# A change to a kernel

A Trainium2 kernel in raw Bass. Each change is traced through the code before it is run; then its result is given, and at the end why.

## The inputs

From the reference program:

~~~python
kernel_name = 'mk_macaron_d1_jaxref_r8_6f883d'
~~~

The reference program's inputs, by name, type and shape:

~~~text
L0_attn_x: float32 [8, 512, 128]
L0_attn_W_dq: float32 [64, 128]
L0_attn_W_uq: float32 [128, 64]
L0_attn_W_dkv: float32 [64, 128]
L0_attn_W_uk: float32 [128, 64]
L0_attn_W_uv: float32 [128, 64]
L0_attn_W_o: float32 [128, 128]
L0_ffn_wqkv: float32 [2, 128, 1536]
L0_ffn_q_scale: float32 [2, 64]
L0_ffn_k_scale: float32 [2, 64]
L0_ffn_wo: float32 [2, 512, 128]
L0_ffn_ln_g: float32 [2, 128]
L0_ffn_ln_b: float32 [2, 128]
L0_ffn_w1: float32 [2, 128, 682]
L0_ffn_b1: float32 [2, 682]
L0_ffn_w2: float32 [2, 341, 128]
L0_ffn_b2: float32 [2, 128]
~~~

## The kernel

This version passes the check below. Parts that the changes do not touch are left out, as marked.

~~~python
from contextlib import ExitStack
import numpy as np
import concourse.bass as bass
from concourse import mybir
F32 = mybir.dt.float32
F32R = mybir.dt.float32r
BF16 = mybir.dt.bfloat16
ALU = mybir.AluOpType
ACT = mybir.ActivationFunctionType
AX_X = mybir.AxisListType.X
P = 128
W = 64
# ... lines 13 to 44 left out
def macaron(nc, x, W_dq, W_uq, W_dkv, W_uk, W_uv, W_o, wqkv, q_scale, k_scale, wo, ln_g, ln_b,
# ... lines 46 to 58 left out
    with top:
# ... lines 60 to 69 left out
        BK = [PAIR[i // 2][:, i % 2, :] for i in range(8)]
# ... lines 71 to 99 left out
        SQ = sb("SQ", [P, 4, 2, T])
# ... lines 101 to 111 left out
        HIGH, LOW = SQ[:, 0:2, :, :], SQ[:, 2:4, :, :]
# ... lines 113 to 127 left out
        with ExitStack() as scope:
# ... lines 129 to 150 left out
            with nc.Block() as block:
# ... lines 152 to 194 left out
                def _(act):
# ... lines 196 to 203 left out
                    for l in range(DEPTH):
                        for c in range(4):
                            nc.scalar.activation(halves(wqkv_h, l, c, True).bitcast(F32R), halves(wqkv_raw, l, c, False), ACT.Copy)
                        last = nc.scalar.activation(wqkv_h[:, l, 2 * NH * DH:].bitcast(F32R), wqkv_raw[:, l, 2 * NH * DH:], ACT.Copy)
                    last.then_inc(high, 1)
                    act.wait_ge(folded, DEPTH)
                    nc.scalar.activation(w1_h[:, :, :].bitcast(F32R), w1g[:, :, :], ACT.Copy).then_inc(high, 1)
# ... lines 211 to 307 left out
        def put_batch(sp, S, b):
            sp.wait_ge(S["ql_ok"], b + 1)
            put_rows(sp, S, b, 0, 0, HIGH[:, 0, b % 2, :])
            put_rows(sp, S, b, 0, 1, HIGH[:, 0, b % 2, :])
            put_rows(sp, S, b, 0, 2, LOW[:, 0, b % 2, :])
            sp.wait_ge(S["kl_ok"], b + 1)
            put_rows(sp, S, b, 1, 0, HIGH[:, 1, b % 2, :])
            put_rows(sp, S, b, 1, 1, LOW[:, 1, b % 2, :])
            put_rows(sp, S, b, 1, 2, HIGH[:, 1, b % 2, :])
# ... lines 317 to 321 left out
        def ffn_phase(load, store, used, attention=False):
            with ExitStack() as scope:
# ... lines 324 to 348 left out
                A, qs_in, ks_in = attention_sems()
# ... lines 350 to 353 left out
                with nc.Block() as block:
                    @block.sync
                    def _(sp):
# ... lines 357 to 370 left out
                        def values(u):
# ... lines 372 to 399 left out
                        def attention_loads():
                            sp.wait_ge(S["ad_ok"], 4 * NU)
                            sp.dma_start(fold3.rearrange("p s e -> p (s e)"), folded_d).then_inc(A["fold_in"], 16)
                        def attention_rows():
                            sp.wait_ge(A["rows_ok"], 1)
                            for e in range(2):
                                put_rows(sp, A, e, 0, 3, LAST[:, 0, :])
                                put_rows(sp, A, e, 1, 3, LAST[:, 1, :])
                            put_batch(sp, A, 0)
# ... lines 409 to 413 left out
                        def run(task, u, *args):
                            if live(u):
                                task(u, *args)
                        for n in range(-3, NU + 4):
# ... lines 418 to 422 left out
                            run(values, n - 1)
# ... lines 424 to 430 left out
                    def _(pe):
# ... lines 432 to 456 left out
                        def values(u, t, k):
# ... lines 458 to 500 left out
                                                 CB[:, :, :].rearrange("p a b -> p (a b)").bitcast(F32R), start=False, stop=True,
                                                 skip_group_check=True).then_inc(S["ca_in"], 1)
                        def sums(u, g, k):
                            pe.wait_ge(S["ex_ok"], 8 * u + 4 * g + 4)
                            claim(k, "dn_ok", 2 * u + g + 1)
                            for i in range(4):
                                last = nc.tensor.matmul(BK[k][32 * i:32 * i + 32, :], ones32[:, :], PT[:, g, i, :],
                                                        start=True, stop=True, skip_group_check=True)
                            last.then_inc(S["dd_in"], 1)
                        def attend(u, j, k):
                            pe.wait_ge(S["ex_ok"], 8 * u + 4 * (j // 2) + 4)
                            pe.wait_ge(S["v1_ok"], 32 * (u + 1))
                            claim(k, "ot_ok", 4 * u + j + 1)
                            for w in range(T // W):
                                for e in range(2):
                                    h = 2 * j + e
                                    last = nc.tensor.matmul(BK[k][e * W:(e + 1) * W, w * W:(w + 1) * W],
                                                            (V1, V0)[w % 2][:, w // 2, h * DH:(h + 1) * DH],
                                                            PT[:, j // 2, h % 4, w * W:(w + 1) * W],
                                                            start=True, stop=True, skip_group_check=True)
                            last.then_inc(S["pv_in"], 1)
                        def join(u, k):
                            pe.wait_ge(S["ot_ok"], 4 * (u + 1))
                            claim(k, "z1_ok", u + 1)
                            for j in range(CH):
                                last = nc.tensor.matmul(BK[k][:, :], wo_s[:, u // NB, j, :], OT[:, j, :],
                                                        start=(j == 0), stop=(j == CH - 1))
                            last.then_inc(S["wo_in"], 1)
                        def center(u, k):
                            pe.wait_ge(S["z1_ok"], u + 1)
                            claim(k, "s2_ok", u + 1)
                            nc.tensor.matmul(BK[k][:, :], cent, Z[:, u % NB, 0:T], start=True,
                                             stop=True).then_inc(S["dt_in"], 1)
                        def variance(u, k):
                            pe.wait_ge(S["s2_ok"], u + 1)
                            claim(k, "vv_ok", u + 1)
                            for t in range(NT):
                                last = nc.tensor.matmul(BK[k][32 * t:32 * t + 32, 0:P], mean32[:, :],
                                                        SQ2[:, t * P:(t + 1) * P], start=True, stop=True,
                                                        skip_group_check=True)
                            last.then_inc(S["var_in"], 1)
                        def hidden(u, e, c, k):
                            l = u // NB
                            pe.wait_ge(S["hnl_ok"], u + 1)
                            claim(k, ("glu_ok", "ge_ok")[e], 3 * u + c + 1)
                            o = e * HID + c * HC
                            for n, (w, h) in enumerate(((w1_h, HNH), (w1_h, HNL), (w1_l, HNH))):
                                last = nc.tensor.matmul(BK[k][0:HCS[c], :], w[:, l, o:o + HCS[c]].bitcast(F32R),
                                                        h[:, :].bitcast(F32R), start=(n == 0), stop=(n == 2))
                            last.then_inc(S[("w1a_in", "w1g_in")[e]], 1)
                        def outward(u, k):
                            pe.wait_ge(S["glu_ok"], 3 * (u + 1))
                            claim(k, "z2_ok", u + 1)
                            for c in range(3):
                                last = nc.tensor.matmul(BK[k][:, :], w2_s[0:HCS[c], u // NB, c, :], GL[0:HCS[c], c, :],
                                                        start=(c == 0), stop=(c == 2))
                            last.then_inc(S["w2_in"], 1)
                        def back(u, k):
                            b = u - NB
                            if b < 0:
                                return
                            pe.wait_ge(S["z2_ok"], u + 1)
                            claim(k, "x_ok", b + 1)
                            for t in range(NT):
                                last = pe.transpose(BK[k][:, t * P:(t + 1) * P], U[:, t, :], ident)
                            last.then_inc(S["zT_in"], 1)
                        def run(task, u, *args):
                            if live(u):
                                task(u, *args)
                        def attention_tokens():
                            pe.wait_ge(A["u_ok"], NT)
                            pe.wait_ge(*readers[5])
                            readers[5] = (A["xt_ok"], 1)
                            for t in range(NT):
                                last = pe.transpose(BK[5][:, t * P:(t + 1) * P], UF[:, t, :], ident)
                            last.then_inc(A["xt_in"], 1)
                        def attention_rows():
                            pe.wait_ge(A["xl_ok"], 1)
                            pe.wait_ge(A["fl_ok"], 1)
                            pe.wait_ge(S["ex_ok"], 8 * NU)
                            for e, ready in ((0, "q_in"), (1, "k_in")):
                                for n, (w, h) in enumerate(((fold_h, XTH), (fold_h, XTL), (fold_l, XTH))):
                                    last = nc.tensor.matmul(BK[1 + e][:, :], w[:, e, :].bitcast(F32R), h[:, 0, :].bitcast(F32R),
                                                            start=(n == 0), stop=(n == 2))
                                last.then_inc(A[ready], 1)
                        pe.wait_ge(S["preset"], PRESETS)
                        for n in range(-3, NU + 4):
                            run(add_max, n - 2, 1)
                            run(norms, n - 1, 7)
                            run(attend, n - 2, 0, 6)
                            run(sums, n - 2, 1, 4)
                            run(back, n - 4, 7)
# ... lines 593 to 608 stand in the diff
                                attention_tokens()
                            run(center, n - 2, 6)
                            run(project, n, 1)
                            run(hidden, n - 3, 1, 2, 7)
                            run(variance, n - 2, 6)
                            run(turn_max, n - 1, 0, 7)
                            run(hidden, n - 3, 0, 0, 6)
                            run(add_max, n - 1, 0)
                            run(hidden, n - 3, 0, 1, 7)
                            run(hidden, n - 3, 0, 2, 6)
                            run(project, n, 2)
                            run(scores, n - 1, 1)
                            run(sums, n - 1, 0, 7)
                            run(project, n, 3)
                            run(turn_max, n - 1, 1, 7)
                            run(outward, n - 3, 6)
                    @block.scalar
                    def _(act):
                        chain = [0]
                        def link(ins):
                            chain[0] += 1
                            ins.then_inc(S["ach"], 1)
                            act.wait_ge(S["ach"], chain[0])
                        def high(u):
                            b = u % NB
                            if u < NB:
                                act.wait_ge(S["z0_ok"], u + 1)
                            else:
                                act.wait_ge(S["z2_ok"], u - NB + 1)
                            if u >= 1:
                                act.wait_ge(S["v_in"], 4 * u)
                                act.wait_ge(S["pr_in"], 4 * u)
                            nc.scalar.activation(HTH[:, :].bitcast(F32R), Z[:, b, 0:T], ACT.Copy).then_inc(S["hth_ok"], 1)
                        def square_a(u, m):
                            act.wait_ge(S["pr_in"], 4 * u + m + 1)
                            if u >= 1:
                                act.wait_ge(S["ss_in"], u)
                            nc.scalar.activation(SQ[:, m, 0, :], BK[4][:, :], ACT.Square).then_inc(S["sa_ok"], 1)
                        def square_b(u, m):
                            act.wait_ge(S["nb_ok"], 4 * u + m + 1)
                            if u >= 1:
                                act.wait_ge(S["ss_in"], u)
                            nc.scalar.activation(SQ[:, m, 1, :], BK[5][:, :], ACT.Square).then_inc(S["sb_ok"], 1)
                        def values(u, t, k):
                            act.wait_ge(S["v_in"], 4 * u + t + 1)
                            if u >= 1:
                                act.wait_ge(S["pv_in"], 4 * u)
                            nc.scalar.activation(V0[:, t, :], BK[k][:, :], ACT.Copy).then_inc(S["ve_ok"], 1)
                        def norms(u):
                            act.wait_ge(S["cl_ok"], u + 1)
                            if u >= 1:
                                for m in range(4):
                                    act.wait_ge(S[f"r_in{m}"], 64 * u)
                            link(nc.scalar.activation(RN[:, :], VN[:, :], ACT.Ln))
                            nc.scalar.activation(RN[:, :], RN[:, :], ACT.Exp, scale=-0.5).then_inc(S["rl_ok"], 1)
                        def softmax_exp(u, g):
                            if u >= 1:
                                act.wait_ge(S["pv_in"], 4 * (u - 1) + 2 * g + 2)
                                act.wait_ge(S["dd_in"], 2 * (u - 1) + g + 1)
                            for i in range(4):
                                act.wait_ge(S["ca_in"], 8 * u + 4 * g + i + 1)
                                nc.scalar.activation(PT[:, g, i, :], BK[i][:, :], ACT.Exp).then_inc(S["ex_ok"], 1)
                        def sums(u, g, k):
                            n = 2 * u + g
                            act.wait_ge(S["dd_in"], n + 1)
                            if n >= 1:
                                act.wait_ge(S["d_out"], 16 * n)
                            nc.scalar.activation(DR[:, :], BK[k][:, :], ACT.Ln).then_inc(S["dn_ok"], 1)
                            act.wait_ge(S["dn_ok"], n + 1)
                            nc.scalar.activation(DR[:, :], DR[:, :], ACT.Exp, scale=-1.0).then_inc(S["dl_ok"], 1)
                        def square_c(u, k):
                            act.wait_ge(S["dt_in"], u + 1)
                            if u >= 1:
                                act.wait_ge(S["hnl_ok"], u)
                                act.wait_ge(S["var_in"], u)
                            nc.scalar.activation(DC[:, :], BK[k][:, :], ACT.Copy)
                            nc.scalar.activation(SQ2[:, :], BK[k][:, :], ACT.Square).then_inc(S["s2_ok"], 1)
                        def variance(u):
                            act.wait_ge(S["vv_ok"], u + 1)
                            if u >= 1:
                                act.wait_ge(S["rv_out"], 16 * u)
                            link(nc.scalar.activation(RV[:, :], VV[:, :], ACT.Ln))
                            nc.scalar.activation(RV[:, :], RV[:, :], ACT.Exp, scale=-0.5).then_inc(S["vl_ok"], 1)
                        def high_hidden(u):
                            act.wait_ge(S["hn_ok"], u + 1)
                            if u >= 1:
                                act.wait_ge(S["w1g_in"], 3 * u)
                                act.wait_ge(S["w1a_in"], 3 * u)
                            nc.scalar.activation(HNH[:, :].bitcast(F32R), DC[:, :], ACT.Copy).then_inc(S["hnh_ok"], 1)
                        def gate(u, c, k):
                            act.wait_ge(S["w1g_in"], 3 * u + c + 1)
                            if u >= 1:
                                act.wait_ge(S["w2_in"], u)
                            nc.scalar.activation(GL[0:HCS[c], c, :], BK[k][0:HCS[c], :], ACT.Gelu,
                                                 bias=b1_s[0:HCS[c], u // NB, 1, c:c + 1]).then_inc(S["ge_ok"], 1)
                            if c == 2:
                                nc.scalar.preload_act_table_set("natural_log_exp_and_others")
                        def run(task, u, *args):
                            if live(u):
                                task(u, *args)
                        def attention_tokens():
                            act.wait_ge(A["fold_in"], 16)
                            act.wait_ge(S["ca_in"], 8 * NU)
                            nc.scalar.activation(fold_h.bitcast(F32R), fold3[:, 0:2, :], ACT.Copy).then_inc(A["fh_ok"], 1)
                        def attention_high():
                            act.wait_ge(A["xt_ok"], 1)
                            act.wait_ge(S["v_in"], 4 * NU)
                            act.wait_ge(S["pr_in"], 4 * NU)
                            nc.scalar.activation(XTH[:, 0, :].bitcast(F32R), XT[:, 0, :], ACT.Copy).then_inc(A["xh_ok"], 1)
                        def attention_rows():
                            act.wait_ge(S["ss_in"], NU)
                            for e, ready, done in ((0, "q_in", "qh_ok"), (1, "k_in", "kh_ok")):
                                act.wait_ge(A[ready], 1)
                                nc.scalar.activation(HIGH[:, e, 0, :].bitcast(F32R), BK[1 + e][:, :], ACT.Copy).then_inc(A[done], 1)
                        nc.scalar.preload_act_table_set("natural_log_exp_and_others")
                        for n in range(-3, NU + 4):
                            run(high_hidden, n - 3)
                            run(square_b, n - 1, 3)
                            run(softmax_exp, n - 2, 1)
                            run(norms, n - 1)
                            run(sums, n - 2, 1, 4)
                            if attention and n == NU + 1:
                                attention_tokens()
                            run(gate, n - 3, 0, 5)
                            if attention and n == NU + 1:
# ... lines 734 to 742 stand in the diff
                            run(square_c, n - 2, 6)
                            run(square_a, n, 1)
                            run(gate, n - 3, 2, 7)
                            run(square_b, n, 1)
                            run(variance, n - 2)
                            run(softmax_exp, n - 1, 0)
                            if attention and n == NU:
                                attention_high()
                            run(square_a, n, 2)
                            run(square_b, n, 2)
                            run(sums, n - 1, 0, 7)
                            run(square_a, n, 3)
                    @block.vector
                    def _(dve):
                        chain = [0]
                        def link(ins):
                            chain[0] += 1
                            ins.then_inc(S["dch"], 1)
                            dve.wait_ge(S["dch"], chain[0])
                        def statistics(u):
                            if u >= NB:
                                return
                            if load:
                                dve.wait_ge(x_in[u], 16)
                            for t in range(NT):
                                norm_stats(dve, S, u * NT + t)
                        def tokens(u):
                            if u >= NB:
                                return
                            if u >= 1:
                                dve.wait_ge(S["uT_in"], u)
                            for t in range(NT):
                                norm_apply(dve, S, u * NT + t, U[:, t, :])
                        def arrive(u, k):
                            if u >= NB:
                                return
                            dve.wait_ge(S["uT_in"], u + 1)
                            nc.vector.tensor_copy(Z[0:W, u, 0:T], BK[k][0:W, :])
                            nc.vector.tensor_copy(Z[W:P, u, 1:T + 1], BK[k][W:P, :]).then_inc(S["z0_ok"], 1)
                        def rotate(u, m, z):
                            l, e = u // NB, m % 2
                            q = cols[:, 6 + 4 * e + 2 * l + z:7 + 4 * e + 2 * l + z]
                            if z == 1:
                                dve.wait_ge(S["pr_in"], 4 * u + m + 1)
                                if 4 * u + m >= 1:
                                    dve.wait_ge(S["ad_ok"], 4 * u + m)
                            else:
                                dve.wait_ge(S["sa_ok"], 4 * u + m + 1)
                            o = 2 * (1 - z)
                            nc.vector.scalar_tensor_tensor(
                                out=TP[:, o:o + 2, :], in0=BK[4 + z][:, :].unsqueeze(1).to_broadcast([P, 2, T]), scalar=q,
                                in1=tab[:, e, :, :], op0=ALU.mult, op1=ALU.mult).then_inc(S[("na_ok", "nb_ok")[z]], 1)
                        def clamp(u, k):
                            dve.wait_ge(S["ss_in"], u + 1)
                            nc.vector.tensor_scalar(VN[:, :], BK[k][:, :], 1e-24, float(2 ** RS2), ALU.max,
                                                    ALU.mult).then_inc(S["cl_ok"], 1)
                        def norms(u):
                            dve.wait_ge(S["rl_ok"], u + 1)
                            link(nc.vector.scalar_tensor_tensor(out=NT_[:, :], in0=RN[:, :], scalar=-0.5, in1=RN[:, :],
                                                                op0=ALU.mult, op1=ALU.mult))
                            link(nc.vector.tensor_tensor(NT_[:, :], NT_[:, :], VN[:, :], ALU.mult))
                            nc.vector.scalar_tensor_tensor(out=RN[:, :], in0=NT_[:, :], scalar=1.5, in1=RN[:, :],
                                                           op0=ALU.add, op1=ALU.mult).then_inc(S["nw_ok"], 1)
                        def maxima(u, g):
                            n = 2 * u + g
                            dve.wait_ge(S["s_in"], n + 1)
                            if n >= 1:
                                dve.wait_ge(S["mt_in"], n)
                            for i in range(4):
                                last = nc.vector.tensor_reduce(MX[:, i, :], BK[i][:, :].rearrange("p (a b) -> p a b", b=32),
                                                               AX_X, ALU.max, apply_transpose=True)
                            last.then_inc(S["mx_ok"], 1)
                        def spread_max(u, g, k):
                            n = 2 * u + g
                            dve.wait_ge(S["mt_in"], n + 1)
                            link(nc.vector.tensor_reduce(CT[:, :], BK[k][0:64, 0:P].rearrange("p (a i) -> p i a", a=4),
                                                         AX_X, ALU.max, negate=True))
                            if n >= 1:
                                dve.wait_ge(S["ca_in"], 4 * n)
                            nc.vector.tensor_tensor(CB[:, :, :].bitcast(F32R), CT[:, :].unsqueeze(1).to_broadcast([64, 16, 32]),
                                                    place[:, :].unsqueeze(2).to_broadcast([64, 16, 32]),
                                                    ALU.mult).then_inc(S["cb_ok"], 1)
                        def attended(u, j, k):
                            dve.wait_ge(S["pv_in"], 4 * u + j + 1)
                            dve.wait_ge(S[("d0_in", "d1_in")[j // 2]], 32 * (u + 1))
                            nc.vector.tensor_tensor(OT[:, j, :], BK[k][:, :], OT[:, j, :], ALU.mult).then_inc(S["ot_ok"], 1)
                        def residual(u, k):
                            b = u % NB
                            dve.wait_ge(S["wo_in"], u + 1)
                            nc.vector.tensor_tensor(Z[0:W, b, 0:T], BK[k][0:W, :], Z[0:W, b, 0:T], ALU.add)
                            nc.vector.tensor_tensor(Z[W:P, b, 1:T + 1], BK[k][W:P, :], Z[W:P, b, 1:T + 1],
                                                    ALU.add).then_inc(S["z1_ok"], 1)
                        def add_eps(u, k):
                            dve.wait_ge(S["var_in"], u + 1)
                            nc.vector.tensor_scalar(VV[:, :], BK[k][:, 0:P], EPS, None, ALU.add).then_inc(S["vv_ok"], 1)
                        def variance(u):
                            dve.wait_ge(S["vl_ok"], u + 1)
                            link(nc.vector.scalar_tensor_tensor(out=VT_[:, :], in0=RV[:, :], scalar=-0.5, in1=RV[:, :],
                                                                op0=ALU.mult, op1=ALU.mult))
                            link(nc.vector.tensor_tensor(VT_[:, :], VT_[:, :], VV[:, :], ALU.mult))
                            nc.vector.scalar_tensor_tensor(out=RV[:, :], in0=VT_[:, :], scalar=1.5, in1=RV[:, :],
                                                           op0=ALU.add, op1=ALU.mult).then_inc(S["vn_ok"], 1)
                        def gated(u, c, k):
                            h_ = HCS[c]
                            dve.wait_ge(S["w1a_in"], 3 * u + c + 1)
                            dve.wait_ge(S["ge_ok"], 3 * u + c + 1)
                            nc.vector.scalar_tensor_tensor(
                                out=GL[0:h_, c, :], in0=BK[k][0:h_, :], scalar=b1_s[0:h_, u // NB, 0, c:c + 1],
                                in1=GL[0:h_, c, :], op0=ALU.add, op1=ALU.mult).then_inc(S["glu_ok"], 1)
                        def outward(u, k):
                            l, b = divmod(u, NB)
                            bias = cols[:, 4 + l:5 + l]
                            dve.wait_ge(S["w2_in"], u + 1)
                            if l == DEPTH - 1:
                                if b >= 1:
                                    dve.wait_ge(S["zT_in"], b)
                                lower, upper = U[0:W, :, :], U[W:P, :, :]
                                lower = lower.rearrange("p t c -> p (t c)")
                                upper = upper.rearrange("p t c -> p (t c)")
                            else:
                                lower, upper = Z[0:W, b, 0:T], Z[W:P, b, 1:T + 1]
                            nc.vector.scalar_tensor_tensor(out=lower, in0=BK[k][0:W, :], scalar=bias[0:W, :],
                                                           in1=Z[0:W, b, 0:T], op0=ALU.add, op1=ALU.add)
                            nc.vector.scalar_tensor_tensor(out=upper, in0=BK[k][W:P, :], scalar=bias[W:P, :],
                                                           in1=Z[W:P, b, 1:T + 1], op0=ALU.add,
                                                           op1=ALU.add).then_inc(S["z2_ok"], 1)
                        def back(u, k):
                            b = u - NB
                            if b < 0:
                                return
                            dve.wait_ge(S["zT_in"], b + 1)
                            xs = X[:, b * NT:(b + 1) * NT, :]
                            nc.vector.scalar_tensor_tensor(out=xs, in0=BK[k][:, :].rearrange("p (t c) -> p t c", t=NT),
                                                           scalar=0.5, in1=xs, op0=ALU.mult,
                                                           op1=ALU.add).then_inc(S["x_ok"], 1)
                        def run(task, u, *args):
                            if live(u):
                                task(u, *args)
                        def attention_norm(b):
                            if b == 0:
                                dve.wait_ge(S["ss_in"], NU)
                            for t in range(NT):
                                norm_apply(dve, A, b * NT + t, (UF[:, t, :], UM[:, 1, t, :])[b])
                        def attention_statistics(b):
                            dve.wait_ge(S["x_ok"], b + 1)
                            for t in range(NT):
                                norm_stats(dve, A, b * NT + t)
                        def attention_tokens():
                            dve.wait_ge(S["s_in"], 2 * NU - 1)
                            dve.wait_ge(A["xt_in"], 1)
                            nc.vector.tensor_copy(XT[:, 0, :], BK[5][:, :]).then_inc(A["xt_ok"], 1)
                        def attention_last():
                            dve.wait_ge(S["ad_ok"], 4 * NU)
                            nc.vector.memset(LAST[:, 0, :], 0.0)
                            nc.vector.tensor_copy(LAST[:, 1, :], one_row.to_broadcast([P, T])).then_inc(A["rows_ok"], 1)
                        def attention_low():
                            dve.wait_ge(A["xh_ok"], 1)
                            nc.vector.tensor_tensor(XTL[:, 0, :].bitcast(F32R), XT[:, 0, :], XTH[:, 0, :],
                                                    ALU.subtract).then_inc(A["xl_ok"], 1)
                        def attention_rows():
                            for e, ready, done in ((0, "qh_ok", "ql_ok"), (1, "kh_ok", "kl_ok")):
                                dve.wait_ge(A[ready], 1)
                                nc.vector.tensor_tensor(LOW[:, e, 0, :].bitcast(F32R), BK[1 + e][:, :], HIGH[:, e, 0, :],
                                                        ALU.subtract).then_inc(A[done], 1)
                        for n in range(-3, NU + 4):
                            if attention and n == NU:
                                attention_norm(0)
                            run(rotate, n, 0, 1)
                            run(rotate, n, 0, 0)
                            run(maxima, n - 1, 0)
                            if attention and n == NU:
                                attention_tokens()
                            run(rotate, n, 1, 1)
                            run(add_eps, n - 2, 6)
                            run(spread_max, n - 1, 0, 7)
                            run(gated, n - 3, 0, 6)
                            run(rotate, n, 1, 0)
                            run(variance, n - 2)
                            run(gated, n - 3, 1, 7)
                            run(gated, n - 3, 2, 6)
                            run(rotate, n, 2, 1)
                            run(rotate, n, 2, 0)
                            run(maxima, n - 1, 1)
                            run(rotate, n, 3, 1)
                            run(spread_max, n - 1, 1, 7)
                            if attention and n == NU:
                                attention_low()
                                attention_last()
                            run(rotate, n, 3, 0)
                            run(outward, n - 3, 6)
                            run(tokens, n + 1)
                            run(clamp, n, 7)
                            run(arrive, n + 1, 7)
                            run(attended, n - 1, 0, 6)
# ... lines 937 to 944 stand in the diff
                            if attention and n == NU:
                                attention_rows()
                            run(residual, n - 1, 7)
                            if attention and n == NU:
                                attention_statistics(1)
                            if attention and n == NU + 1:
                                attention_norm(1)
                    @block.gpsimd
                    def _(pool):
                        nc.gpsimd.memset(Z[W:P, :, 0:1], 0.0).then_inc(S["preset"], 1)
                        pool.wait_ge(S["preset"], 1)
                        nc.gpsimd.tensor_tensor(V1[W:P, 0, :].bitcast(F32R), tab[W:P, 0, 0, :], tab[W:P, 0, 0, :], ALU.subtract).then_inc(S["preset"], 1)
                        pool.wait_ge(S["preset"], 2)
                        def tokens(u):
                            if u < NB:
                                norm_rstd(pool, S, u)
                        def low(u):
                            pool.wait_ge(S["hth_ok"], u + 1)
                            nc.gpsimd.tensor_tensor(HTL[:, :].bitcast(F32R), Z[:, u % NB, 0:T], HTH[:, :],
                                                    ALU.subtract).then_inc(S["htl_ok"], 1)
                        def rotate(u, m):
                            pool.wait_ge(S["na_ok"], 4 * u + m + 1)
                            pool.wait_ge(S["nb_ok"], 4 * u + m + 1)
                            if u >= 1:
                                pool.wait_ge(S["s_in"], 2 * (u - 1) + m // 2 + 1)
                            nc.gpsimd.tensor_tensor(QK[:, m, 0, :], TP[:, 2, :], TP[:, 1, :], ALU.subtract)
                            nc.gpsimd.tensor_tensor(QK[:, m, 1, :], TP[:, 0, :], TP[:, 3, :], ALU.add).then_inc(S["ad_ok"], 1)
                        def norms(u, m):
                            pool.wait_ge(S["ad_ok"], 4 * u + m + 1)
                            pool.wait_ge(S[f"r_in{m}"], 64 * (u + 1))
                            nc.gpsimd.tensor_tensor(QK[:, m, :, :], QK[:, m, :, :],
                                                    RB[:, m, :].unsqueeze(1).to_broadcast([P, 2, T]),
                                                    ALU.mult).then_inc(S["nr_ok"], 1)
                        def hidden(u):
                            pool.wait_ge(S["s2_ok"], u + 1)
                            pool.wait_ge(S["rb_in"], 16 * (u + 1))
                            nc.gpsimd.tensor_tensor(DC[:, :], DC[:, :], RB2[:, :], ALU.mult).then_inc(S["hn_ok"], 1)
                        def attention_fold():
                            pool.wait_ge(A["fh_ok"], 1)
                            nc.gpsimd.tensor_tensor(fold_l.bitcast(F32R), fold3[:, 0:2, :], fold_h,
                                                    ALU.subtract).then_inc(A["fl_ok"], 1)
                        def low_hidden(u):
                            pool.wait_ge(S["hnh_ok"], u + 1)
                            nc.gpsimd.tensor_tensor(HNL[:, :].bitcast(F32R), DC[:, :], HNH[:, :],
                                                    ALU.subtract).then_inc(S["hnl_ok"], 1)
                        def run(task, u, *args):
                            if live(u):
                                task(u, *args)
                        for n in range(-3, NU + 4):
                            run(rotate, n - 1, 2)
                            run(hidden, n - 3)
                            run(tokens, n)
                            run(low_hidden, n - 3)
                            if attention and n == NU + 1:
                                attention_fold()
                                norm_rstd(pool, A, 1)
                            run(rotate, n - 1, 3)
                            run(norms, n - 1, 0)
                            run(low, n)
                            run(norms, n - 1, 1)
                            if attention and n == NU:
                                norm_rstd(pool, A, 0)
                            run(norms, n - 1, 2)
                            run(rotate, n, 0)
                            run(norms, n - 1, 3)
                            run(rotate, n, 1)
                stack.pop()
                phase[0] += 1
                return list(S.values()) + x_in
        def mla_phase(used):
            with ExitStack() as scope:
                stack.append(scope)
                ALLG = NB * GROUPS
                FILLS = [((3, 0),), ((2, 0), (0, 3 * P)), ((1, 0),)]
                DIAG = [(3 * P, T), (2 * P, T), (P, 2 * P)]
                FILLS_T = [((0, 0),), ((3, 0), (1, P)), ((2, 0),)]
                DIAG_T = [(0, P), (0, 2 * P), (0, P)]
                WIDTH_T = [T, T, 2 * P]
                AT_T = {j: n * T + o for n, fill in enumerate(FILLS_T) for j, o in fill}
# ... lines 1024 to 1058 left out
                with nc.Block() as block:
# ... lines 1060 to 1079 left out
                    def _(pe):
# ... lines 1081 to 1091 left out
                        def values(b):
# ... lines 1093 to 1162 left out
                        def attend(G, j):
# ... lines 1164 to 1181 left out
                        for m in range(STEPS):
# ... lines 1183 to 1191 left out
                            if m == FIRST_V:
                                values(0)
                            if batch_at(m, V_AT):
                                values(batch_at(m, V_AT))
# ... lines 1196 to 1199 left out
                            for j in PV_LAG:
                                g = group_at(m, PV_LAG[j])
                                if g is not None:
                                    attend(g, j)
# ... lines 1204 to 1207 left out
                    def _(act):
                        def values(b):
# ... lines 1210 to 1212 left out
                            nc.scalar.activation(VL[:, b % 2, :, :, 0:DG],
                                                 BK[B_PREP][:, :].rearrange("p (t h d) -> p t h d", t=NT, h=NG),
                                                 ACT.Copy).then_inc(S["vl_ok"], 1)
                        def high_q(b):
# ... lines 1217 to 1219 left out
                            nc.scalar.activation(HIGH[:, 0, b % 2, :].bitcast(F32R), BK[B_PREP][:, :],
                                                 ACT.Copy).then_inc(S["qh_ok"], 1)
                        def high_k(b):
                            act.wait_ge(S["k_in"], b + 1)
                            nc.scalar.activation(HIGH[:, 1, b % 2, :].bitcast(F32R), BK[B_PREP][:, :],
                                                 ACT.Copy).then_inc(S["kh_ok"], 1)
# ... lines 1226 to 1233 left out
                        def turn_out(G):
# ... lines 1235 to 1237 left out
                            nc.scalar.activation(OTL[:, :], BK[B_O][:, :], ACT.Copy).then_inc(S["ot_ok"], 1)
                        def high_x(b):
# ... lines 1240 to 1242 left out
                            nc.scalar.activation(XTH[:, b % 2, :].bitcast(F32R), XT[:, b % 2, :],
                                                 ACT.Copy).then_inc(S["xh_ok"], 1)
                        for m in range(STEPS):
                            G, r = divmod(m, UN)
                            if m == FIRST_VL:
                                values(0)
                            if batch_at(m, VL_AT):
                                values(batch_at(m, VL_AT))
# ... lines 1251 to 1262 left out
                    def _(dve):
# ... lines 1264 to 1279 left out
                        def low_rows(b, s, high, low):
                            dve.wait_ge(S[high], b + 1)
                            nc.vector.tensor_tensor(LOW[:, s, b % 2, :].bitcast(F32R), BK[B_PREP][:, :],
                                                    HIGH[:, s, b % 2, :], ALU.subtract).then_inc(S[low], 1)
# ... lines 1284 to 1357 left out
                return list(S.values()) + qs_in + ks_in
# ... lines 1359 to 1383 left out
~~~

## The check

Each version is built for the chip and then run in the instruction-level simulator with its race detector on. The run must end, and the outputs must be finite and agree with the reference within bounds. A version can fail by a data race, a semaphore race, a deadlock, NaN or inf, wrong values, a read of memory that it has not written, or a refusal by the build. The simulator fills memory that was never written with NaN and refuses most reads of bytes that still belong to an earlier tile. The race detector takes semaphore waits and drains, with what follows from them, as order. Queue order serves between TensorE's matmuls and transposes, except in the row-tile case below; on another engine it does not order a compute instruction's write after an earlier compute instruction's read, whatever the distance. It also counts as data races, when nothing orders them, two engines on one PSUM bank and 32-partition quadrant, reads included; two matmuls from different row tiles of one tiling mode into one bank and quadrant; and two Pool instructions in which different Q7 cores both read or both write the same 16 partitions, the cores being counted from each operand's start partition. A wait on an engine's compute instruction covers its earlier compute instructions. Most reads of SBUF or PSUM bytes last written under another tensor's name are refused, padding included.

## Change 1, to the kernel above

~~~diff
--- before.py
+++ after.py
@@ -593,16 +593,16 @@
                             run(tokens, n, 7)
                             run(hidden, n - 3, 1, 0, 5)
                             run(attend, n - 2, 1, 6)
-                            run(attend, n - 2, 2, 4)
+                            run(attend, n - 2, 2, 0)
+                            run(attend, n - 2, 3, 1)
                             run(values, n - 1, 0, 2)
                             run(values, n - 1, 1, 3)
-                            run(attend, n - 2, 3, 5)
-                            run(values, n - 1, 2, 7)
-                            run(values, n - 1, 3, 4)
+                            run(values, n - 1, 2, 6)
+                            run(values, n - 1, 3, 7)
+                            run(hidden, n - 3, 1, 1, 6)
                             if attention and n == NU + 1:
                                 attention_rows()
                             run(join, n - 2, 7)
-                            run(hidden, n - 3, 1, 1, 6)
                             run(project, n, 0)
                             run(scores, n - 1, 0)
                             if attention and n == NU:
@@ -734,9 +734,9 @@
                                 attention_rows()
                             run(values, n - 1, 0, 2)
                             run(values, n - 1, 1, 3)
-                            run(values, n - 1, 2, 7)
+                            run(values, n - 1, 2, 6)
                             run(high, n)
-                            run(values, n - 1, 3, 4)
+                            run(values, n - 1, 3, 7)
                             run(square_a, n, 0)
                             run(gate, n - 3, 1, 6)
                             run(square_b, n, 0)
@@ -937,8 +937,8 @@
                             run(norms, n)
                             run(attended, n - 1, 1, 6)
                             run(back, n - 3, 7)
-                            run(attended, n - 1, 2, 4)
-                            run(attended, n - 1, 3, 5)
+                            run(attended, n - 1, 2, 0)
+                            run(attended, n - 1, 3, 1)
                             run(statistics, n + 2)
                             if attention and n == NU - 1:
                                 attention_statistics(0)
~~~

### Trace

1. The diff, in order.
 - TensorE loop: `attend` j=2 moves from bank 4 to bank 0, and j=3 from bank 5 to bank 1 and ahead of all four `values`. `values` t=2 moves from bank 7 to 6, t=3 from bank 4 to 7. `hidden(n - 3, 1, 1, 6)` moves from after `join` to before `attention_rows` and `join`.
 - ScalarE loop: `values` t=2 reads bank 6, t=3 reads bank 7.
 - VectorE loop: `attended` j=2 reads bank 0, j=3 reads bank 1.
 No shape, semaphore name or SBUF buffer changes.

2. Do readers and writers still agree on banks? TensorE attend banks are 6, 6, 0, 1; VectorE `attended` reads 6, 6, 0, 1. TensorE values banks are 2, 3, 6, 7; ScalarE reads 2, 3, 6, 7. `hidden` e=1 banks are 5, 6, 7; `gate` reads 5, 6, 7. All match.

3. Do the new `attend` writes overrun score readers? Banks 0 to 3 hold scores, read last by `nc.scalar.activation(PT[:, g, i, :], BK[i][:, :], ACT.Exp)`, which raises `ex_ok`. For u=0, j=2 waits `ex_ok` >= 8*0 + 4*1 + 4 = 8; for a middle u=3, >= 32; for u=NU-1, >= 8*NU. That is all eight exponentials of unit u, both groups, so bank 0 and bank 1 are drained. The body of `claim` is left out; its shape shows in `pe.wait_ge(*readers[5])` followed by a new `readers[5]`: it waits for the bank's previous reader and records the next. The explicit `ex_ok` wait is enough here without it.

4. Do the next scores overrun `attended` in banks 0 and 1? In the loop, `join(n - 2, 7)` waits `ot_ok` >= 4*(u+1) with u = n-2 and precedes `scores(n - 1, 0)`. `attended` j=3 raises `ot_ok` to exactly 4*(u+1), so both new reads are complete before group 0's scores rewrite the banks. For n=2, u=0 the count is 4, as needed. This closes for the ordinary trips.

5. `values` on banks 6 and 7: bank 6 was last `attend` j=1, reader `ot_ok` 4u+2. VectorE raises that after `attended(.., 1, 6)`, which waits only `pv_in` 4u+2 and the `d0_in` transfer. No dependence on the later `values`, so the claim can be met. Bank 7 was last `back` or `tokens`, read by VectorE (`x_ok`, `z0_ok`) without need of `values`. `high(n)` on ScalarE waits `v_in` >= 4n, the count after `values(n-1, 3)`; TensorE reaches that without waiting for `high`. ScalarE then evacuates t=3, and `join`'s claim on 7 can proceed. No cycle appears.

6. The moved `hidden(n - 3, 1, 1, 6)`: its bank is released by `values` t=2's `ve_ok`, issued by ScalarE before `high(n)`. Its consumer `gate(n - 3, 1, 6)` stands after `square_a(n, 0)`, which needs `project(n, 0)`; TensorE issues that later without needing that gate, since the next bank-6 claim is `center`, further on. No hang.

7. The branches for the attention phase also use fixed banks. TensorE `attention_rows`, at n = NU+1, writes `BK[1 + e][:, :]`, that is banks 1 and 2, with no call to `claim`. Its waits are `A["xl_ok"]` >= 1, `A["fl_ok"]` >= 1 and `S["ex_ok"]` >= 8*NU. Question: after the change, does any of them cover the last reader of bank 1?

8. The accesses at the end: at n = NU+1, u = n-2 = NU-1 is live. TensorE issues `attend(NU-1, 2, 0)`, then `attend(NU-1, 3, 1)`, raising `pv_in` to 4*NU. `values` with u = NU is not live. Then come `hidden(NU-2, 1, 1, 6)` and `attention_rows`; `join`, the holder of the `ot_ok` >= 4*NU wait, stands after it. VectorE reads bank 1 in `attended(NU-1, 3, 1)` after `pv_in` >= 4*NU, and raises `ot_ok` to 4*NU. The first matmul of `attention_rows` with e=0 overwrites the same whole bank, all 128 partitions.

9. Each route from that read to that write, tested.
 - `ex_ok` >= 8*NU: raised by ScalarE before `attend` j=3 even started; says nothing of the VectorE read.
 - `xl_ok`: raised by `attention_low` on VectorE at n = NU, which stands before `attended(n - 1, 0, 6)` in that trip; earlier than the read.
 - `fl_ok`: Pool's `attention_fold`, after `fh_ok` from ScalarE `attention_tokens`, which waits `fold_in` and `ca_in` 8*NU. Before that ScalarE runs `high_hidden(NU-2)`, `softmax_exp(NU-1, 1)` and `sums(NU-1, 1, 4)`. `high_hidden` hangs on `hn_ok`, from Pool's `hidden(NU-2)` needing `s2_ok` and `rb_in`, whose VectorE source `variance(NU-2)` stands earlier in trip n = NU. Pool's preceding `low_hidden` hangs on `hnh_ok`. None follows the j=3 read.
 - `hidden(NU-2, 1, 1, 6)` between them: its claim on bank 6 meets the reader of `attend` j=1, `ot_ok` = 4*(NU-1)+2 = 4*NU-2, two short of the read. Its `hnl_ok` wait is NU-1, already needed by `hidden(.., 1, 0, 5)`.
 So no wait supplies 4*NU. Before the change bank 1's last reader there was the exponential, exactly what the `ex_ok` line covers.

10. Could VectorE's queue rescue it? VectorE `attention_rows` follows `attended`, but it only orders later VectorE work, not TensorE's write. The Trainium skill's PSUM page says a TensorE write and a VectorE access to one bank and quadrant at once are a collision that the hardware does not arbitrate. The pair is therefore unordered both as a write after a read and as a bank conflict. Bank 2 is untouched by the new attends; bank 0 is not written by `attention_rows`.

11. Weighing: steps 3 to 6 close, with no cycle. The unordered pair on bank 1 exists on every schedule of the phase that has `attention` set; the call site is left out, but the MLA phase uses HIGH and LOW in the form these rows fill. Wrong values could also follow if the matmul lands first, yet the detector meets the unordered pair. The forecast is a data race on PSUM bank 1 between `attended(NU-1, 3, 1)` and TensorE's `attention_rows`.

Verdict before the run: it fails with a data race (chance of passing: 5 in 100).

### Result

The version failed with a data race.

~~~text
PsumBankConflict: PSUM bank conflict (core 0): DVE READ(banks0) and the earlier PE WRITE(banks0) both use PSUM bank 1, partitions 0-31, and nothing orders them: the earlier instruction is PE instruction #4714 and engine DVE is only synchronized with PE instructions through #4708.
Prior Instruction I-6749 :  PE Matmult out=[dt.float32@banks0_set+512:[[1024, 128], [1, 512]]] in=[dt.float32r@rounded_0_set:[[2048, 128], [1, 512]], dt.float32r@spread_0_set+256:[[512, 128], [1, 128]]] start_tensor_calc=False stop_tensor_calc=True tile_size=(128, 128) tile_position=(0, 0)  update:S[q_in_mla]++1
Current Instruction I-10043 : DVE TensorTensor wait:S[d1_in_ffn]>=512 out=[dt.float32@OT_1_set+1536:[[2048, 128], [1, 512]]] in=[dt.float32@banks0_set+512:[[1024, 128], [1, 512]], dt.float32@OT_1_set+1536:[[2048, 128], [1, 512]]] op=AluOpType.mult  update:S[ot_ok_ffn]++1
~~~

## Trying a fix

Steps 8 and 9 found it: the DVE read is `attended(NU-1, 3, 1)`, waiting `d1_in` 512, so NU is 16; the PE write raises `q_in`. PE #4714 lies past the covered #4708. TensorE's `attention_rows` must wait for `ot_ok` at 4*NU.

~~~diff
--- before.py
+++ after.py
@@ -578,4 +578,5 @@
                             pe.wait_ge(A["xl_ok"], 1)
                             pe.wait_ge(A["fl_ok"], 1)
+                            pe.wait_ge(S["ot_ok"], 4 * NU)
                             pe.wait_ge(S["ex_ok"], 8 * NU)
                             for e, ready in ((0, "q_in"), (1, "k_in")):
~~~

The wait for 64 increments of `ot_ok` puts the last `attended` read before the bank 1 write. A cycle is the new risk, but that read needs only matmuls issued earlier and the `d1_in` transfer. ScalarE and SP each run `sums` for unit NU-1, group 1 before their own `attention_rows`, so the transfer cannot depend on those rows. `join` takes the same count later. Left-out claims and the later MLA phase leave a small risk of a hidden second fault. Chance of passing: 90 in 100.

The patched version passed the check.

The run confirms the wait: the rule that met the pair no longer does, no cycle arose, and values agree; no chip ran the patched version. It cures the fault, giving up the overlap of the q and k matmuls with the last `attended`. "Needs only matmuls issued earlier" is too narrow: `gated`, earlier in VectorE's queue, also waits for `ge_ok` from ScalarE. Calling `attention_rows` after `join` is another place, not run.

## Why change 1 failed

A fixed wait protects a PSUM bank only while it covers the bank's last reader; the check's text counts two engines on one bank and quadrant, with nothing to order them, as a data race, and the message reports exactly that. Before the change that reader was the exponential, which `ex_ok` covers, and `attend` 3 used bank 5. A chip can be harmed too: the Trainium skill's PSUM page says such a collision raises an error and corrupts reads, and a matmul landing first leaves q rows for `attended` (not run).

The trace in hindsight. Steps 8 and 9 decided it: the read at `ot_ok` 4*NU = 64, and no wait before the q matmuls reaching it.

Step 5 is false in "Bank 7 was last `back` or `tokens`". At n = NB, `back(n - 4, 7)` returns because b = -4, and VectorE's `arrive` returns at u >= NB, so the last live bank-7 call is likely `norms(n - 1, 7)`, read by `clamp`; the finding is untouched.

Step 9's 4*NU-2 = 62 recounts correctly. Its account of what precedes `fl_ok`, and the bodies of `claim` and `live`, rested partly on left-out lines; the message settles that nothing there ordered the pair, and that the attention branch runs. The patched version's pass bears out that the missing order was the whole fault that the check met.

To carry over. When a PSUM result moves to another bank, check each writer that uses that bank without the claim helper: its waits, with what follows from them, must put it after the new last reader, here with `ot_ok`, since `ex_ok` does not.
